# A change to a kernel

A Trainium2 kernel in raw Bass. Each change is traced through the code before it is run; then its result is given, and at the end why.

## The inputs

From the reference program:

~~~python
kernel_name = 'mk_flamingo_gated_d1_seqx_r8_6c934b'
~~~

The reference program's inputs, by name, type and shape:

~~~text
x: float32 [16, 128, 256]
ctx_2048: float32 [16, 128, 256]
mask_Bx1x2048_fk1: float32 [16, 1, 256]
g_xattn: float32 [1]
g_ffn: float32 [1]
L0_xattn_Wq: float32 [128, 128]
L0_xattn_bq: float32 [128]
L0_xattn_Wk: float32 [128, 128]
L0_xattn_bk: float32 [128]
L0_xattn_Wv: float32 [128, 128]
L0_xattn_bv: float32 [128]
L0_ffn_W_gate: float32 [16, 256]
L0_ffn_W_qkv: float32 [768, 256]
~~~

## The kernel

This version passes the check below. Parts that the changes do not touch are left out, as marked.

~~~python
from contextlib import ExitStack
import concourse.bass as bass
from concourse import mybir
F32 = mybir.dt.float32
BF16 = mybir.dt.bfloat16
ALU = mybir.AluOpType
ACT = mybir.ActivationFunctionType
AX = mybir.AxisListType
P = 128
LEVELS = 3
BANK = 512
EPS = 1e-5
NEG = 1000000.0
PAIRS = [(0, 0), (1, 0), (2, 0), (0, 1), (1, 1), (0, 2)]
Q_RUNS = [(0, 0, 3), (3, 0, 2), (5, 0, 1)]
K_RUNS = [(0, 0, 3), (3, 1, 2), (5, 2, 1)]
MAX_ROW = 96
ROWS = MAX_ROW + LEVELS
# ... lines 19 to 25 stand in the diff
        self.c = c
    def __add__(self, n):
        return Batch(self.c + n)
    def times(self, f, extra=0):
        return f * self.c + extra
    def uses(self, f, extra=0, ring=2):
        return f * (self.c // ring) + extra
    @property
    def index(self):
        return self.c
    def slot(self, ring=2):
        return self.c % ring
def reached(eng, semaphore, b, per_batch, extra=0):
    if b.times(per_batch, extra) > 0:
        eng.wait_ge(semaphore, b.times(per_batch, extra))
class Chain:
    def __init__(self, eng, sem):
        self.eng, self.sem, self.n = eng, sem, 0
    def mark(self, instruction):
        instruction.then_inc(self.sem, 1)
        self.n += 1
        return self.n
    def passed(self, mark):
        self.eng.wait_ge(self.sem, mark)
    def __call__(self, instruction):
        self.passed(self.mark(instruction))
def flamingo_kernel(nc, x, ctx_in, mask, g_xattn, g_ffn, Wq, bq, Wk, bk, Wv, bv, W_gate, W_qkv, out):
    B, T, C = x.shape
    H = W_gate.shape[0]
    DX = T // H
    DF = C // H
    PT = C // P
    GROUPS = 4
    HP = H // 2
    NP = len(PAIRS)
    MAX_X = NP * (DX + 1)
    ROWS_X = MAX_X + LEVELS
    assert T == P and C == PT * P and ROWS_X <= HALF and NP * DF == MAX_ROW
# ... lines 64 to 70 stand in the diff
        def sb(name, shape, dt=F32):
            return stack.enter_context(nc.sbuf_tensor(name, shape, dt))
        def sem(name):
            return stack.enter_context(nc.semaphore(name))
        psum = stack.enter_context(nc.psum_tensor("psum", [P, 8, BANK], F32))
        BANK_PV, BANK_A, BANK_B, BANK_C = 4, 5, 6, 7
        bank_max = [0, BANK_A, BANK_B]
# ... lines 78 to 89 left out
        wT = sb("wT", [P, 3, P])
# ... lines 91 to 93 left out
        bv_all = sb("bv_all", [P, P])
        gates_in = sb("gates_in", [P, 2])
        gates = sb("gates", [P, 2])
        mask_rows = sb("mask_rows", [B * PT, P])
        mask_col = sb("mask_col", [P, B * PT])
        mask_gate = sb("mask_gate", [P, B * PT])
        mask_b = sb("mask_b", [B, C])
        aug_f = sb("aug_f", [B, 2, C])
        aug_r = sb("aug_r", [B, 2, C])
        aug_levels = sb("aug_levels", [B, 2, LEVELS, C], BF16)
        wfT = sb("wfT", [P, PT, 3 * C])
        wgT = sb("wgT", [P, PT, H])
        xs = sb("xs", [P, B, C])
        ctx = sb("ctx", [P, RING, C])
        mask_all = sb("mask_all", [P, RING, C])
        stats = sb("stats", [P, 2, 6])
        meanvar = sb("meanvar", [P, 2, 2])
        rstd = sb("rstd", [P, 2, 2])
# ... lines 112 to 115 left out
        qk_levels = sb("qk_levels", [P, 2, 2, LEVELS, C], BF16)
        v_sum = sb("v_sum", [P, PT, P])
        v_cols = sb("v_cols", [P, V_RING, PT, H, 32])
        stacks = sb("stacks", [P, RING, 2, HP, C], BF16)
        qf_stack = sb("qf_stack", [ROWS, RING, H, T], BF16)
        one_rows = sb("one_rows", [LEVELS, HP * C], BF16)
        neg_max = sb("neg_max", [P, 2, 2, HP * PT])
        max_rest = sb("max_rest", [P, 2, HP * PT])
        max_levels = sb("max_levels", [P, 2, LEVELS, HP * PT], BF16)
        max_rows = sb("max_rows", [LEVELS * H * PT, P], BF16)
# ... lines 126 to 137 left out
        qf_lev = sb("qf_lev", [P, LEVELS, PT * T], BF16)
# ... lines 139 to 149 left out
        vf_cols = sb("vf_cols", [P, RING, P // GROUPS])
        kf_stack = sb("kf_stack", [ROWS, RING, T], BF16)
        neg_max_f = sb("neg_max_f", [P, H])
        maxf_rest = sb("maxf_rest", [P, H])
        maxf_levels = sb("maxf_levels", [P, LEVELS * H], BF16)
        maxf_rows = sb("maxf_rows", [LEVELS * H, P], BF16)
# ... lines 156 to 160 left out
        S = {}
        for name in (
            "weights_in bias_in gates_in bv_in maskrow_in mask_in qkv_in "
            "const_ready pool_chain dve_chain fill_ready ones_in causal_ready w_transposed w_copied "
            "wf_transposed wf_copied "
            "bias_ordered bias_mm bias_copied tanh_done aug_ready maskT_mm maskcol_ready aug_written vcols_zero vcols_ready "
            "norm_stats rstd_ready xn_ready qk_mm v_mm qk_copied v_added qk_masked qk_high qk_resid qk_mid qk_low v_ready "
            "scores_max max_taken max_split maxT_mm maxT_copied scores_exp exp_done pv_done pv_copied "
            "outT_mm attn_normed attnT_mm x_updated "
            "f_stats f_rstd f_xn f_xnT_mm f_xnT f_kv_mm f_gq_mm f_logit f_gate_e f_selected f_q_copied f_q_high f_q_resid f_q_mid "
            "f_q_low f_kT_in f_kT_mm f_kT f_scores_max f_max_taken f_max_split f_maxT_mm f_maxT_copied f_scores_exp "
            "f_exp_done f_masked f_pv_done f_pv_copied f_outT_mm f_y_ready f_out_ready"
# ... lines 173 to 201 stand in the diff
        def live(b):
            return 0 <= b.c < B
        def lagged(s, n, lag, per_batch):
            return (s + -1, n - lag + per_batch) if n < lag else (s, n - lag)
        block = stack.enter_context(nc.Block())
# ... lines 207 to 213 stand in the diff
            for n, v in enumerate((bq, bk)):
                sp.dma_start(bias_rows[:, n, :], v.rearrange("(a n) -> a n", a=1)).then_inc(S["bias_in"], DMA)
# ... lines 216 to 229 stand in the diff
                             one_rows[:, :].unsqueeze(1).to_broadcast([LEVELS, RING, HP * C])).then_inc(S["ones_in"], DMA)
            sp.wait_ge(S["aug_ready"], 1)
            for pair, level, n in Q_RUNS:
                sp.dma_start(aug_pairs[:, 0, pair:pair + n], aug_levels[:, 0, level:level + n]).then_inc(S["aug_written"], DMA)
            for pair, level, n in K_RUNS:
                sp.dma_start(aug_pairs[:, 1, pair:pair + n], aug_levels[:, 1, level:level + 1].to_broadcast([B, n, C]))\
                    .then_inc(S["aug_written"], DMA)
            def load_inputs(b):
                if not live(b):
                    return
                reached(sp, S["v_mm"], b, 1, 1 - RING)
                reached(sp, S["qk_masked"], b, 1, 1 - RING)
                sp.dma_start(ctx[:, b.slot(RING), :], ctx_in[b.index]).then_inc(in_loaded[b.slot(RING)], DMA)
                sp.dma_start(mask_all[:, b.slot(RING), :], mask[b.index].to_broadcast([P, C]))\
                    .then_inc(in_loaded[b.slot(RING)], DMA)
                load_x(b.index)
            def write_levels(b):
# ... lines 247 to 277 stand in the diff
                sp.wait_ge(S["maxT_copied"], b.times(1, 1))
                for par in range(2):
                    first = par * HALF + MAX_X
                    sp.dma_start(stacks[first:first + LEVELS, b.slot(RING), 0],
# ... lines 282 to 294 stand in the diff
                if joins(s, 0, 0):
                    causal_step(Batch(s.c - JOIN))
            def write_f_levels(b):
                if not live(b):
                    return
                sp.wait_ge(S["f_q_low"], b.times(1, 1))
                for t in range(PT):
                    n = DF // PT
                    sp.dma_start(qf_levels[b.index][:, t * n:(t + 1) * n].rearrange("l d h c -> (d h) l c"),
                                 qf_lev[:, :, t * T:(t + 1) * T]).then_inc(f_levels_out[b.slot()], DMA)
            def load_f_stack(b):
                if not live(b):
                    return
                sp.wait_ge(f_levels_out[b.slot()], b.uses(PT * DMA, PT * DMA))
                for pair, level, n in Q_RUNS:
                    sp.dma_start(qf_stack[pair * DF:(pair + n) * DF, b.slot(RING), :, :],
                                 qf_levels[b.index][level:level + n].rearrange("l d h c -> (l d) h c"))\
                        .then_inc(f_stack_in[b.slot()], DMA)
            def load_f_max(b):
# ... lines 314 to 316 left out
                sp.dma_start(qf_stack[MAX_ROW:ROWS, b.slot(RING), :, :], maxf_rows[:, :])\
                    .then_inc(f_max_in[b.slot()], DMA)
            def store(b):
# ... lines 320 to 322 left out
                sp.dma_start(out[b.index], xs[:, b.index, :]).then_inc(out_written, DMA)
            def causal_step(s):
                load_f_stack(s + 2)
                load_f_max(s + 1)
                write_f_levels(s + 3)
# ... lines 328 to 334 stand in the diff
        @block.gpsimd
        def _(pool):
            chain = Chain(pool, S["pool_chain"])
            chain(nc.gpsimd.memset(ident[:, :], 0.0))
# ... lines 339 to 343 left out
            def inverse_std(r, ready, signal, b):
                pool.wait_ge(ready, b.times(1, 1))
                nc.gpsimd.tensor_tensor(r[:, 1:2], r[:, 0:1], half_power[:, :], ALU.pow).then_inc(signal, 1)
            def fill_values(first, last):
                pool.wait_ge(S["vcols_zero"], 1 if first == 0 else 2)
                for n in range(first, last):
                    for slot in range(2):
                        view = v_cols[:, n, :, :, :].rearrange("p t (r s j) x -> p (t r) s j x", s=2, j=GROUPS)
                        nc.gpsimd.memset(view[:, :, slot, :, 2 * DX + slot:2 * DX + slot + 1], 1.0)\
                            .then_inc(S["vcols_ready"], 1)
                pool.wait_ge(S["vcols_ready"], 2 * last)
            def fill_causal():
                chain(nc.gpsimd.memset(causal_bf[:, :], 0.0))
                chain(nc.gpsimd.affine_select(out=causal_bf[:, :], in_=causal_bf[:, :], compare_op=ALU.is_ge, fill=-1e30,
                                              base=0, pattern=[[-1, P]], channel_multiplier=1))
                chain(nc.gpsimd.memset(vf_cols[:, :, :], 0.0))
                chain(nc.gpsimd.memset(vf_cols[:, :, DF:DF + 1], 1.0))
                for h in range(H):
# ... lines 362 to 379 stand in the diff
                    pool.wait_ge(S["qk_high"], new.times(2, 2))
                    nc.gpsimd.tensor_tensor(qk_rest[:, :, :], qk_f[:, :, :], levels[:, :, 0, :], ALU.subtract)\
                        .then_inc(S["qk_resid"], 1)
                    pool.wait_ge(S["v_added"], new.times(1, 1))
                    if new.c == 0:
                        pool.wait_ge(S["maskcol_ready"], 1)
                    reached(pool, S["pv_done"], new, 4, 4 - 4 * V_RING)
                    for t in range(PT):
                        for slot in range(2):
                            dst = v_cols[:, new.slot(V_RING), t, :, :].rearrange("p (r s j) x -> p r s j x", s=2, j=GROUPS)
                            src = v_sum[:, t, :].rearrange("p (r s j d) -> p r s j d", s=2, j=GROUPS, d=DX)
                            col = mask_col[:, bass.ds(new.times(PT, t), 1)]
                            last = nc.gpsimd.tensor_tensor(
# ... lines 393 to 403 stand in the diff
                before, new = s + -1, s + 3
                def mask_probs(b, n):
                    pool.wait_ge(S["f_exp_done"], b.times(4, n + 1))
                    part = probs_f[:, b.slot(), n * BANK:(n + 1) * BANK]
# ... lines 408 to 410 left out
                if live(new):
                    inverse_std(rstd_f, S["f_stats"], S["f_rstd"], new)
# ... lines 413 to 422 left out
                if live(before):
                    pool.wait_ge(S["f_y_ready"], before.times(1, 1))
                    nc.gpsimd.tensor_tensor(xs[:, before.index, :], y_f[:, :], xs[:, before.index, :], ALU.add)\
# ... lines 426 to 428 left out
        def _(pe):
# ... lines 430 to 432 left out
            for n in range(3):
                last = nc.tensor.transpose(psum[:, BANK_A, n * P:(n + 1) * P], w_rows[:, n, :], ident[:, :])
            last.then_inc(S["w_transposed"], 1)
# ... lines 436 to 439 left out
            pe.wait_ge(S["w_copied"], 3)
            def turn_mask():
                pe.wait_ge(S["maskrow_in"], DMA)
                nc.tensor.transpose(psum[:, bank_max[0], 0:B * PT], mask_rows[:, :], ident[0:B * PT, 0:B * PT])\
# ... lines 444 to 450 stand in the diff
                mm(psum[:, BANK_C, 0:C], wT[:, 0, :], xn[:, :], start=True, stop=True)
                mm(psum[:, BANK_C, C:2 * C], wT[:, 1, :], ctx[:, b.slot(RING), :], start=True, stop=True)\
                    .then_inc(S["qk_mm"], 1)
            def project_v(b):
                pe.wait_ge(S["qk_copied"], b.times(2, 2))
                for t in range(PT):
                    last = mm(psum[:, BANK_C, t * P:(t + 1) * P], ctx[:, b.slot(RING), t * P:(t + 1) * P], wT[:, 2, :],
                              start=True, stop=True)
# ... lines 459 to 465 stand in the diff
                last = mm(psum[:, bank_max[b.times(H, h) % len(bank_max)], t * C:(t + 1) * C],
                          stacks[first:first + MAX_X, b.slot(RING), 0, h // 2, t * P:(t + 1) * P],
                          stacks[first:first + MAX_X, b.slot(RING), 1, h // 2, :], start=True, stop=True)
                if t == PT - 1:
# ... lines 470 to 476 stand in the diff
                                    max_levels[:, :, :, :].rearrange("p r l x -> p (r l x)"),
                                    ident_bf[:, :]).then_inc(S["maxT_mm"], 1)
            def exp_free(b, h):
                if h == 0:
                    if b.c == 0:
                        pe.wait_ge(S["ones_in"], 2 * DMA)
                    pe.wait_ge(max_in[b.slot()], b.uses(2 * DMA, 2 * DMA))
                reached(pe, S["exp_done"], b, H, h - 1)
            def exp_scores(b, h, t):
                first = h % 2 * HALF
                last = mm(psum[:, bank_exp[h % 2], t * C:(t + 1) * C],
                          stacks[first:first + ROWS_X, b.slot(RING), 1, h // 2, t * P:(t + 1) * P],
                          stacks[first:first + ROWS_X, b.slot(RING), 0, h // 2, :], start=True, stop=True)
                if t == PT - 1:
                    last.then_inc(S["scores_exp"], 1)
            def value_product(b, quad, t):
# ... lines 493 to 498 left out
                for j in range(GROUPS):
                    last = mm(psum[j * 32:(j + 1) * 32, BANK_PV, region * C:(region + 1) * C],
                              v_cols[:, b.slot(V_RING), t, GROUPS * quad + j, :],
# ... lines 502 to 506 left out
            def turn_outputs(b):
                reached(pe, S["x_updated"], b, 1)
                if b.c == B - 1:
# ... lines 510 to 536 left out
            def cross_step(s):
# ... lines 538 to 540 left out
                for h in range(H):
# ... lines 542 to 553 left out
                        b, q = (b + -1, GROUPS - 1) if quad == 0 else (b, quad - 1)
                        if live(b):
                            value_product(b, q, j // 2)
                    if h == 3 and live(s):
                        turn_max(s)
# ... lines 559 to 569 stand in the diff
                            pe.wait_ge(S["wf_copied"], PT + ffn_weights_due(s + -1))
                        turn_outputs(out_b)
                    if h == 6 and live(out_b):
                        turn_back(out_b)
                    if joins(s, h, JOIN_HEAD):
                        causal_step(Batch(s.c - JOIN))
# ... lines 576 to 580 left out
            def f_project_kv(b):
                reached(pe, S["f_selected"], b, 1)
                for c in range(PT):
                    last = mm(psum[:, BANK_A, :], xnT[:, c, :], wfT[:, c, C:3 * C], start=(c == 0), stop=(c == PT - 1))
                last.then_inc(S["f_kv_mm"], 1)
            def f_project_gq(b):
                pe.wait_ge(S["f_xnT"], b.times(1, 1))
                if b.c < 2:
                    pe.wait_ge(S["maxT_copied"], B - 1 + b.c)
# ... lines 590 to 600 left out
            def f_max_scores(b, n):
                if n == 0:
                    pe.wait_ge(S["f_kT"], b.times(1, 1))
                    pe.wait_ge(f_stack_in[b.slot()], b.uses(len(Q_RUNS) * DMA, len(Q_RUNS) * DMA))
                if n == 1:
                    reached(pe, S["f_maxT_copied"], b, 1)
                    if b.c < 2:
                        pe.wait_ge(S["x_updated"], B - 1 + b.c)
                reached(pe, S["f_max_taken"], b, 4, n - 1)
                bank = bank_max_f[n % 2]
                mm(psum[:, bank, :].rearrange("p (h t) -> p h t", h=GROUPS), ident_bf[:, :],
                   causal_bf[:, :].unsqueeze(1).to_broadcast([P, GROUPS, T]), start=True, stop=False,
                   skip_group_check=True)
                for j in range(GROUPS):
                    last = mm(psum[:, bank, j * T:(j + 1) * T],
                              qf_stack[0:MAX_ROW, b.slot(RING), GROUPS * n + j, :],
                              kf_stack[0:MAX_ROW, b.slot(RING), :], start=False, stop=(j == GROUPS - 1),
                              skip_group_check=True)
                last.then_inc(S["f_scores_max"], 1)
            def f_turn_max(b):
                pe.wait_ge(S["f_max_split"], b.times(1, 1))
                nc.tensor.transpose(psum[0:LEVELS * H, bank_max_f[1], 0:P // 2].bitcast(BF16), maxf_levels[:, :],
                                    ident_bf[:, :]).then_inc(S["f_maxT_mm"], 1)
            def f_exp_scores(b, n):
                if n == 0:
                    pe.wait_ge(f_max_in[b.slot()], b.uses(DMA, DMA))
                reached(pe, S["f_exp_done"], b, 4, n - 1)
                mm(psum[:, bank_exp[n % 2], :], kf_stack[:, b.slot(RING), :],
                   qf_stack[:, b.slot(RING), GROUPS * n:GROUPS * (n + 1), :], start=True, stop=True)\
                    .then_inc(S["f_scores_exp"], 1)
            def f_value_product(b):
                pe.wait_ge(S["f_masked"], b.times(4, 4))
                for n in range(GROUPS):
                    last = mm(psum[32 * n:32 * (n + 1), BANK_PV, :], vf_cols[:, b.slot(RING), :],
# ... lines 635 to 642 left out
            def causal_step(s):
                before, nxt, nxt2, new = s + -1, s + 1, s + 2, s + 3
                if s.c == -3:
                    pe.wait_ge(S["causal_ready"], 1)
                    pe.wait_ge(S["max_taken"], H * B)
# ... lines 648 to 666 left out
                if live(nxt2):
                    f_turn_k(nxt2)
            schedule(cross_step, causal_step)
        @block.scalar
# ... lines 671 to 682 stand in the diff
                     bias_rows[:, n, :].rearrange("a (h r d) -> a d r h", r=2, d=DX), scale=scale).then_inc(S["bias_ordered"], 1)
            act.wait_ge(S["bias_mm"], 1)
            for n in range(2):
                copy(bias_col[:, n:n + 1], psum[:, BANK_B, n:n + 1]).then_inc(S["bias_copied"], 1)
            def cross_step(s):
                before = s + -1
                def copy_max(b):
                    act.wait_ge(S["maxT_mm"], b.times(1, 1))
                    if b.c >= 1:
                        last = b + -1
                        act.wait_ge(max_in[last.slot()], last.uses(2 * DMA, 2 * DMA))
                    copy(max_rows[:, :], psum[0:LEVELS * H * PT, BANK_C, 0:P // 2].bitcast(BF16))\
                        .then_inc(S["maxT_copied"], 1)
                def copy_ffn_weights(part):
                    act.wait_ge(S["wf_transposed"], part + 1)
                    if part == 0:
                        for c in range(PT):
                            copy(wfT[:, c, 0:C].rearrange("p (d h) -> p h d", h=H),
                                 psum[:, BANK_D, c * C:(c + 1) * C].rearrange("p (h d) -> p h d", h=H),
                                 scale=FFN_SCALE).then_inc(S["wf_copied"], 1)
                    elif part < 3:
                        copy(wfT[:, :, part * C:(part + 1) * C],
                             psum[:, BANK_D, :].rearrange("p (c o) -> p c o", c=PT)).then_inc(S["wf_copied"], 1)
                    else:
                        copy(wgT[:, :, :], psum[:, BANK_D, 0:PT * H].rearrange("p (c h) -> p c h", c=PT))\
                            .then_inc(S["wf_copied"], 1)
                for h in range(H):
# ... lines 710 to 718 left out
                        copy_max(s)
                    if h == 15 and live(before):
                        act.wait_ge(S["pv_done"], before.times(4, 4))
                        copy(pv_out[:, :], psum[:, BANK_PV, :]).then_inc(S["pv_copied"], 1)
# ... lines 723 to 729 stand in the diff
                                if new.c == 0:
# ... lines 731 to 750 stand in the diff
                        nc.scalar.activation(gates[:, :], gates_in[:, :], ACT.Tanh).then_inc(S["tanh_done"], 1)
                    if joins(s, h, JOIN_HEAD):
                        causal_step(Batch(s.c - JOIN))
            def causal_step(s):
# ... lines 755 to 759 left out
                for n in range(4):
                    if n == 2 and live(new):
                        act.wait_ge(S["f_xnT_mm"], new.times(1, 1))
                        copy(xnT[:, :, :], psum[:, BANK_B, 0:PT * T].rearrange("p (c t) -> p c t", c=PT))\
# ... lines 764 to 768 left out
                if live(new):
                    act.wait_ge(S["f_gq_mm"], new.times(1, 1))
                    reached(act, S["f_q_low"], new, 1)
                    copy(logit[:, :], psum[:, BANK_C, PT * T:PT * T + H])
                    copy(qf_f[:, :], psum[:, BANK_C, 0:PT * T]).then_inc(S["f_q_copied"], 1)
                    act.wait_ge(S["f_q_copied"], new.times(1, 1))
                    if new.c >= 1:
                        last = new + -1
                        act.wait_ge(f_levels_out[last.slot()], last.uses(PT * DMA, PT * DMA))
                    copy(qf_lev[:, 0, :], qf_f[:, :]).then_inc(S["f_q_high"], 1)
                if live(nxt):
                    act.wait_ge(S["f_maxT_mm"], nxt.times(1, 1))
                    if nxt.c >= 1:
                        last = nxt + -1
                        act.wait_ge(f_max_in[last.slot()], last.uses(DMA, DMA))
                    copy(maxf_rows[:, :], psum[0:LEVELS * H, bank_max_f[1], 0:P // 2].bitcast(BF16))\
                        .then_inc(S["f_maxT_copied"], 1)
                if live(s):
                    act.wait_ge(S["f_pv_done"], s.times(1, 1))
                    copy(pvf_out[:, :], psum[:, BANK_PV, :]).then_inc(S["f_pv_copied"], 1)
                if live(new):
                    act.wait_ge(S["f_q_resid"], new.times(1, 1))
                    copy(qf_lev[:, 1, :], qf_rest[:, :]).then_inc(S["f_q_mid"], 1)
                if live(nxt2):
                    act.wait_ge(S["f_kT_mm"], nxt2.times(1, 1))
                    copy(kf_stack[:, nxt2.slot(RING), :], psum[0:ROWS, bank_max_f[0], 0:T // 2].bitcast(BF16))\
                        .then_inc(S["f_kT"], 1)
            schedule(cross_step, causal_step)
        @block.vector
# ... lines 798 to 804 stand in the diff
                chain(v.tensor_scalar(aug_f[:, 1, :], mask_b[:, :], 1.0, NEG, ALU.subtract, ALU.mult))
                chain(v.tensor_copy(aug_levels[:, :, 0, :], aug_f[:, :, :]))
                chain(v.tensor_tensor(aug_r[:, :, :], aug_f[:, :, :], aug_levels[:, :, 0, :], ALU.subtract))
                chain(v.tensor_copy(aug_levels[:, :, 1, :], aug_r[:, :, :]))
# ... lines 809 to 820 left out
            def moments(part, b, st, mv, r, signal, mark=None):
                if part == 0:
                    return chain.mark(v.bn_stats(st, xs[:, b.index, :]))
# ... lines 824 to 828 left out
            def normalise(b, dst, mv, r, signal):
                v.tensor_scalar(dst[:, :], xs[:, b.index, :], mv[:, 0:1], r[:, 1:2], ALU.subtract, ALU.mult)\
                    .then_inc(signal, 1)
            def normalise_outputs(part, b, mark=None):
                rows = psum[:, BANK_D, :].rearrange("p (g j x) -> p g j x", g=2 * PT, j=GROUPS)
                if part == 0:
                    dve.wait_ge(S["outT_mm"], b.times(1, 1))
                    return chain.mark(v.reciprocal(recip[:, :].rearrange("p (g j s) -> p g j s", g=2 * PT, j=GROUPS),
                                                   rows[:, :, :, 2 * DX:2 * DX + 2]))
                chain.passed(mark)
                if part == 1:
                    return chain.mark(v.tensor_tensor(
                        recip_g[:, :].rearrange("p (t n) -> p t n", t=PT), recip[:, :].rearrange("p (t n) -> p t n", t=PT),
                        mask_gate[:, bass.ds(b.times(PT), PT)].unsqueeze(2).to_broadcast([P, PT, 2 * 8]), ALU.mult))
                dst = attn_t[:, :, :].rearrange("p t (r s j d) -> p (t r) s j d", r=2, s=2, j=GROUPS)
                scale = recip_g[:, :].rearrange("p (g j s) -> p g j s", g=2 * PT, j=GROUPS)
                for slot in range(2):
                    last = v.tensor_tensor(dst[:, :, slot, :, :], rows[:, :, :, slot * DX:(slot + 1) * DX],
                                           scale[:, :, :, slot].unsqueeze(3).to_broadcast([P, 2 * PT, GROUPS, DX]),
                                           ALU.mult)
                last.then_inc(S["attn_normed"], 1)
            def cross_step(s):
                out_b, nxt = s + -2, s + 1
                split = stat = norm = None
                def split_part(part, mark):
                    return split_max(part, neg_max[:, s.slot()], [max_levels[:, :, l, :] for l in range(LEVELS)],
                                     max_rest[:, :, :], S["max_split"], mark)
# ... lines 856 to 867 stand in the diff
                for h in range(H):
                    if live(nxt):
                        dve.wait_ge(S["scores_max"], nxt.times(H, h + 1))
                        v.tensor_reduce(out=neg_max[:, nxt.slot(), h % 2, h // 2 * PT:(h // 2 + 1) * PT],
# ... lines 872 to 874 left out
                    if joins(s, h, 12):
                        causal_step(Batch(s.c - JOIN))
                    if h == 0:
                        if live(s):
# ... lines 879 to 893 stand in the diff
                            reached(dve, S["v_ready"], new, 1)
                            v.tensor_tensor(v_sum[:, :, :],
# ... lines 896 to 904 stand in the diff
                        v.tensor_scalar(mask_gate[:, :], mask_col[:, :], gates[:, 0:1], None, ALU.mult)
                    if h == 2 and live(out_b):
                        norm = normalise_outputs(0, out_b)
                        norm = normalise_outputs(1, out_b, norm)
                    if h == 4 and live(out_b):
                        normalise_outputs(2, out_b, norm)
                    if h == 8 and live(out_b):
                        dve.wait_ge(S["attnT_mm"], out_b.times(1, 1))
                        v.tensor_tensor(xs[:, out_b.index, :], psum[:, BANK_D, 0:C], xs[:, out_b.index, :], ALU.add)\
                            .then_inc(S["x_updated"], 1)
            def choose_head(part, mark=None):
# ... lines 916 to 919 left out
                if part == 1:
                    return chain.mark(v.tensor_tensor(rank[:, :], rank[:, :], first_head[:, :], ALU.mult))
# ... lines 922 to 924 left out
            def lay_out_k(part, mark):
                k_rows = kf_rows[:, 0:MAX_ROW].rearrange("p (g d) -> p g d", d=DF)
                kk = kv_one[:, 0, :].unsqueeze(1)
                chain.passed(mark)
                if part == 0:
                    return chain.mark(v.tensor_copy(k_rows[:, 0:3, :], kk.to_broadcast([P, 3, DF])))
                if part == 1:
                    return chain.mark(v.tensor_tensor(kf_rest[:, :, :], kk.to_broadcast([P, 2, DF]), k_rows[:, 0:2, :],
# ... lines 933 to 936 left out
            def finish(part, b, mark=None):
# ... lines 938 to 941 left out
                if part == 1:
                    chain.passed(mark)
                    return chain.mark(v.tensor_scalar(recip_fg[:, :], recip_f[:, :], gates[:, 1:2], None, ALU.mult))
                if part == 2:
                    if b.c + 4 >= B:
                        reached(dve, S["f_out_ready"], b, 1)
                    chain.passed(mark)
                    v.tensor_tensor(y_f[:, :].rearrange("p (g j d) -> p j g d", g=GROUPS, j=GROUPS), rows[:, :, :, 0:DF],
                                    recip_fg[:, :].rearrange("p (j g) -> p j g", j=GROUPS).unsqueeze(3)
                                    .to_broadcast([P, GROUPS, GROUPS, DF]), ALU.mult).then_inc(S["f_y_ready"], 1)
            def causal_step(s):
                before, nxt, nxt2, new = s + -1, s + 1, s + 2, s + 3
                stat = split = kv = gate = head = norm = None
# ... lines 955 to 961 left out
                def split_part(part, mark=None):
                    if live(nxt):
                        return split_max(part, neg_max_f[:, :], [maxf_levels[:, l * H:(l + 1) * H] for l in range(LEVELS)],
                                         maxf_rest[:, :], S["f_max_split"], mark)
                def moments_part(part, mark=None):
                    if live(new):
                        return moments(part, new, stats_f[:, :], meanvar_f[:, :], rstd_f[:, :], S["f_stats"], mark)
# ... lines 969 to 979 left out
                stat = moments_part(0)
# ... lines 981 to 984 left out
                stat = moments_part(1, stat)
# ... lines 986 to 988 left out
                moments_part(2, stat)
# ... lines 990 to 1008 left out
                if live(nxt2):
                    chain.passed(head)
                    dve.wait_ge(S["f_kv_mm"], nxt2.times(1, 1))
                    v.tensor_tensor(kv_sel[:, :, :, :], psum[:, BANK_A, :].rearrange("p (k h d) -> p k h d", k=2, h=H),
                                    chosen[:, :].unsqueeze(1).unsqueeze(3).to_broadcast([P, 2, H, DF]), ALU.mult)\
# ... lines 1014 to 1022 left out
                if live(nxt2):
                    chain.passed(gate)
                    v.tensor_scalar(vf_cols[:, nxt2.slot(RING), 0:DF], kv_one[:, 1, :], gate_sum[:, 1:2], None, ALU.mult)
# ... lines 1026 to 1032 left out
def kernel(**inputs):
# ... lines 1034 to 1039 left out
    for name in _INS:
        a = _np.ascontiguousarray(inputs[name])
        arrays[f"in_{name}"] = a
        args.append(nc.dram_tensor(f"in_{name}", a.shape, _mybir.dt.from_np(a.dtype), kind="ExternalInput").ap())
    x = inputs["x"]
    out = nc.dram_tensor("out", x.shape, _mybir.dt.float32, kind="ExternalOutput").ap()
# ... lines 1046 to 1048 left out
~~~

## The check

Each version is built for the chip and then run in the instruction-level simulator with its race detector on. The run must end, and the outputs must be finite and agree with the reference within bounds. A version can fail by a data race, a semaphore race, a deadlock, NaN or inf, wrong values, a read of memory that it has not written, or a refusal by the build. The simulator fills memory that was never written with NaN and refuses most reads of bytes that still belong to an earlier tile.

## Change 1, to the kernel above

~~~diff
--- before.py
+++ after.py
@@ -19,7 +19,7 @@
 HALF = 64
 RING = 4
 LAG = 11
-V_RING = 5
+V_RING = 6
 DMA = 16
 class Batch:
     def __init__(self, c):
@@ -64,7 +64,7 @@
     assert P // GROUPS >= 2 * DX + 2 and H == GROUPS * GROUPS
     XATTN_SCALE = float(DX) ** -0.5
     FFN_SCALE = float(DF) ** -0.5
-    levels_x = nc.dram_tensor("levels_x", (B, 2, LEVELS, DX, 2, HP, C), BF16).ap()
+    pairs = nc.dram_tensor("pairs", (B, 2, NP, DX, 2, HP, C), BF16).ap()
     aug_pairs = nc.dram_tensor("aug_pairs", (B, 2, NP, C), BF16).ap()
     qf_levels = nc.dram_tensor("qf_levels", (B, LEVELS, DF, H, T), BF16).ap()
     with ExitStack() as stack:
@@ -173,29 +173,30 @@
         ).split():
             S[name] = sem(name)
         in_loaded = [sem(f"in_loaded{i}") for i in range(RING)]
+        x_loaded = [sem(f"x_loaded{i}") for i in range(RING)]
         levels_out = [sem(f"levels_out{i}") for i in range(2)]
-        stack_in = [sem(f"stack_in{i}") for i in range(2)]
+        stack_in = [sem(f"stack_in{i}") for i in range(RING)]
         max_in = [sem(f"max_in{i}") for i in range(2)]
         f_levels_out = [sem(f"f_levels_out{i}") for i in range(2)]
         f_stack_in = [sem(f"f_stack_in{i}") for i in range(2)]
         f_max_in = [sem(f"f_max_in{i}") for i in range(2)]
         out_written = sem("out_written")
         MAX_COLS = LEVELS * HP * PT
-        IN_DMAS = 3
-        STACK_DMAS = 2 * (len(Q_RUNS) + len(K_RUNS) + 2)
+        LEVEL_DMAS = len(Q_RUNS) + len(K_RUNS)
+        STACK_DMAS = 2 + 4
         def schedule(cross_step, causal_step):
-            for s in range(-3, B + 2):
+            for s in range(-4, B + 2):
                 cross_step(Batch(s))
             for s in range(1, B + 1):
                 causal_step(Batch(s))
         def entering(s):
-            return [s + 3] if live(s + 3) else []
+            return [s + 4] if live(s + 4) else []
         JOIN = B + 1
         JOIN_HEAD = 11
         def joins(s, h, place):
             return s.c - JOIN >= -3 and h == (place if s.c - JOIN > -3 or place < JOIN_HEAD else H - 1)
         def moments_due(s):
-            return [s + 4] if live(s + 4) else []
+            return [s + 5] if live(s + 5) else []
         FFN_WEIGHTS = 4
         def ffn_weights_due(s):
             return s.c - FFN_WEIGHTS if 0 <= s.c - FFN_WEIGHTS < 4 else None
@@ -207,7 +208,7 @@
         @block.sync
         def _(sp):
             def load_x(b):
-                sp.dma_start(xs[:, b, :], x[b]).then_inc(in_loaded[b % RING], DMA)
+                sp.dma_start(xs[:, b, :], x[b]).then_inc(x_loaded[b % RING], DMA)
             load_x(0)
             for n, w in enumerate((Wq, Wk, Wv)):
                 sp.dma_start(w_rows[:, n, :], w).then_inc(S["weights_in"], DMA)
@@ -216,14 +217,14 @@
             sp.dma_start(ctx[:, 0, :], ctx_in[0]).then_inc(in_loaded[0], DMA)
             sp.dma_start(mask_all[:, 0, :], mask[0].to_broadcast([P, C])).then_inc(in_loaded[0], DMA)
             sp.dma_start(mask_b[:, :], mask.rearrange("b a c -> (b a) c")).then_inc(S["mask_in"], DMA)
+            sp.dma_start(mask_rows[:, :], mask.rearrange("b a (t p) -> (b a t) p", p=P)).then_inc(S["maskrow_in"], DMA)
             load_x(1)
-            sp.dma_start(mask_rows[:, :], mask.rearrange("b a (t p) -> (b a t) p", p=P)).then_inc(S["maskrow_in"], DMA)
+            sp.dma_start(ctx[:, 1, :], ctx_in[1]).then_inc(in_loaded[1], DMA)
+            sp.dma_start(mask_all[:, 1, :], mask[1].to_broadcast([P, C])).then_inc(in_loaded[1], DMA)
+            sp.dma_start(bv_all[:, :], bv.rearrange("(a n) -> a n", a=1).to_broadcast([P, P])).then_inc(S["bv_in"], DMA)
             for n, v in enumerate((g_xattn, g_ffn)):
                 sp.dma_start(gates_in[:, n:n + 1], v.rearrange("(a n) -> a n", a=1).to_broadcast([P, 1]))\
                     .then_inc(S["gates_in"], DMA)
-            sp.dma_start(ctx[:, 1, :], ctx_in[1]).then_inc(in_loaded[1], DMA)
-            sp.dma_start(mask_all[:, 1, :], mask[1].to_broadcast([P, C])).then_inc(in_loaded[1], DMA)
-            sp.dma_start(bv_all[:, :], bv.rearrange("(a n) -> a n", a=1).to_broadcast([P, P])).then_inc(S["bv_in"], DMA)
             sp.wait_ge(S["fill_ready"], 1)
             for par in range(2):
                 sp.dma_start(stacks[par * HALF + MAX_X:par * HALF + ROWS_X, :, 1, :, :],
@@ -247,31 +248,29 @@
                 if not live(b):
                     return
                 sp.wait_ge(S["qk_low"], b.times(1, 1))
-                sp.dma_start(levels_x[b.index].rearrange("s l d r h c -> (d r h) (s l) c"),
-                             qk_levels[:, b.slot()].rearrange("p s l c -> p (s l) c")).then_inc(levels_out[b.slot()], DMA)
+                for pair, level, n in Q_RUNS:
+                    sp.dma_start(pairs[b.index][0, pair:pair + n].rearrange("n d r h c -> (d r h) n c"),
+                                 qk_levels[:, b.slot(), 0, level:level + n, :]).then_inc(levels_out[b.slot()], DMA)
+                for pair, level, n in K_RUNS:
+                    sp.dma_start(pairs[b.index][1, pair:pair + n].rearrange("n d r h c -> (d r h) n c"),
+                                 qk_levels[:, b.slot(), 1, level:level + 1, :].to_broadcast([P, n, C]))\
+                        .then_inc(levels_out[b.slot()], DMA)
             def load_stack(b):
                 if not live(b):
                     return
-                sp.wait_ge(levels_out[b.slot()], b.uses(DMA, DMA))
+                sp.wait_ge(levels_out[b.slot()], b.uses(LEVEL_DMAS * DMA, LEVEL_DMAS * DMA))
+                if b.c == 0:
+                    sp.wait_ge(S["aug_written"], 2 * LEVELS * DMA)
                 for par in range(2):
                     first = par * HALF
-                    for pair, level, n in Q_RUNS:
-                        sp.dma_start(stacks[first + pair * DX:first + (pair + n) * DX, b.slot(RING), 0]
-                                     .rearrange("p h c -> p (h c)"),
-                                     levels_x[b.index][0, level:level + n, :, par].rearrange("l d h c -> (l d) (h c)"))\
-                            .then_inc(stack_in[b.slot()], DMA)
-                    for pair, level, n in K_RUNS:
-                        sp.dma_start(stacks[first + pair * DX:first + (pair + n) * DX, b.slot(RING), 1]
-                                     .rearrange("p h c -> p (h c)"),
-                                     levels_x[b.index][1, level, :, par].rearrange("d h c -> d (h c)").unsqueeze(0)
-                                     .to_broadcast([n, DX, HP * C])).then_inc(stack_in[b.slot()], DMA)
-                    if b.c == 0 and par == 0:
-                        sp.wait_ge(S["aug_written"], 2 * LEVELS * DMA)
+                    sp.dma_start(stacks[first:first + NP * DX, b.slot(RING)].rearrange("p s h c -> p s (h c)"),
+                                 pairs[b.index][:, :, :, par].rearrange("s n d h c -> (n d) s (h c)"))\
+                        .then_inc(stack_in[b.slot(RING)], DMA)
                     first += NP * DX
                     for side in range(2):
                         sp.dma_start(stacks[first:first + NP, b.slot(RING), side],
                                      aug_pairs[b.index][side].unsqueeze(1).to_broadcast([NP, HP, C]))\
-                            .then_inc(stack_in[b.slot()], DMA)
+                            .then_inc(stack_in[b.slot(RING)], DMA)
             def load_max(b):
                 if not live(b):
                     return
@@ -282,13 +281,18 @@
                                  max_rows[par * MAX_COLS:(par + 1) * MAX_COLS, :])\
                         .then_inc(max_in[b.slot()], DMA)
             def cross_step(s):
+                if s.c < -1:
+                    if s.c < -2:
+                        load_inputs(s + 6)
+                    write_levels(s + 4)
+                    load_stack(s + 4)
                 if s.c >= 0:
                     load_max(s)
-                    load_stack(s + 2)
-                load_inputs(s + 5)
-                write_levels(s + 3)
-                if s.c < -1:
-                    load_stack(s + 3)
+                    if s.c > 0:
+                        load_stack(s + 2)
+                    write_levels(s + 3)
+                if s.c >= -1:
+                    load_inputs(s + 5)
                 if s.c == 1:
                     sp.dma_start(wqkv_rows[:, :, :], W_qkv.rearrange("(n p) c -> p n c", p=P)).then_inc(S["qkv_in"], DMA)
                     sp.dma_start(wgate_rows[:, :], W_gate).then_inc(S["qkv_in"], DMA)
@@ -328,7 +332,7 @@
                 store(s + -1)
             schedule(cross_step, causal_step)
             for i in range(2):
-                sp.wait_ge(levels_out[i], B // 2 * DMA)
+                sp.wait_ge(levels_out[i], B // 2 * LEVEL_DMAS * DMA)
                 sp.wait_ge(f_levels_out[i], B // 2 * PT * DMA)
             sp.wait_ge(S["aug_written"], 2 * LEVELS * DMA)
             sp.wait_ge(out_written, B * DMA)
@@ -362,18 +366,17 @@
                     nc.gpsimd.memset(first_head[:, h:h + 1], float(H - h))
                 nc.gpsimd.memset(kf_rows[:, :], 1.0).then_inc(S["causal_ready"], 1)
             def cross_step(s):
+                if s.c == -4:
+                    fill_values(0, 2)
+                    inverse_std(rstd[:, 0, :], S["norm_stats"], S["rstd_ready"], Batch(0))
                 if s.c == -3:
-                    inverse_std(rstd[:, 0, :], S["norm_stats"], S["rstd_ready"], Batch(0))
-                    nc.gpsimd.memset(one_rows[:, :], 1.0).then_inc(S["fill_ready"], 1)
-                    fill_values(0, V_RING // 2)
-                if s.c == -2:
-                    fill_values(V_RING // 2, V_RING)
+                    fill_values(2, V_RING)
                 if s.c == -1:
                     fill_causal()
                 for new in entering(s):
                     levels = qk_levels[:, new.slot()]
                     pool.wait_ge(S["qk_copied"], new.times(2, 2))
-                    pool.wait_ge(in_loaded[new.slot(RING)], new.uses(IN_DMAS * DMA, IN_DMAS * DMA, RING))
+                    pool.wait_ge(in_loaded[new.slot(RING)], new.uses(2 * DMA, 2 * DMA, RING))
                     nc.gpsimd.tensor_tensor(qk_f[:, :, :], qk_raw[:, :, :],
                                             mask_all[:, new.slot(RING), :].unsqueeze(1).to_broadcast([P, 2, C]),
                                             ALU.mult).then_inc(S["qk_masked"], 1)
@@ -393,11 +396,11 @@
                                 dst[:, :, slot, :, slot * DX:(slot + 1) * DX], src[:, :, slot, :, :],
                                 col.unsqueeze(2).unsqueeze(3).to_broadcast([P, 2, GROUPS, DX]), ALU.mult)
                     last.then_inc(S["v_ready"], 1)
+                    for b in moments_due(s):
+                        inverse_std(rstd[:, b.slot(), :], S["norm_stats"], S["rstd_ready"], b)
                     pool.wait_ge(S["qk_mid"], new.times(2, 2))
                     nc.gpsimd.tensor_tensor(levels[:, :, 2, :], qk_rest[:, :, :], levels[:, :, 1, :], ALU.subtract)\
                         .then_inc(S["qk_low"], 1)
-                for b in moments_due(s):
-                    inverse_std(rstd[:, b.slot(), :], S["norm_stats"], S["rstd_ready"], b)
                 if joins(s, 0, 0):
                     causal_step(Batch(s.c - JOIN))
             def causal_step(s):
@@ -444,7 +447,7 @@
                     .then_inc(S["maskT_mm"], 1)
             def project_qk(b, turned):
                 pe.wait_ge(S["xn_ready"], b.times(1, 1))
-                pe.wait_ge(in_loaded[b.slot(RING)], b.uses(IN_DMAS * DMA, IN_DMAS * DMA, RING))
+                pe.wait_ge(in_loaded[b.slot(RING)], b.uses(2 * DMA, 2 * DMA, RING))
                 if turned:
                     pe.wait_ge(S["maxT_copied"], turned.times(1, 1))
                 reached(pe, S["v_added"], b, 1)
@@ -459,7 +462,7 @@
                 last.then_inc(S["v_mm"], 1)
             def max_free(b, h):
                 if h == 0:
-                    pe.wait_ge(stack_in[b.slot()], b.uses(STACK_DMAS * DMA, STACK_DMAS * DMA))
+                    pe.wait_ge(stack_in[b.slot(RING)], b.uses(STACK_DMAS * DMA, STACK_DMAS * DMA, RING))
                 reached(pe, S["max_taken"], b, H, h + 1 - len(bank_max))
             def max_scores(b, h, t):
                 first = h % 2 * HALF
@@ -470,7 +473,7 @@
                     last.then_inc(S["scores_max"], 1)
             def turn_max(b):
                 pe.wait_ge(S["max_split"], b.times(1, 1))
-                pe.wait_ge(S["v_added"], min(b.c + 3, B))
+                pe.wait_ge(S["v_added"], min(b.c + 4, B))
                 if b.c == B - 1:
                     pe.wait_ge(S["f_q_copied"], 1)
                 nc.tensor.transpose(psum[0:LEVELS * H * PT, BANK_C, 0:P // 2].bitcast(BF16),
@@ -559,11 +562,11 @@
                     if h == 10 and ffn_weights_due(s) is not None:
                         turn_ffn_weights(s, ffn_weights_due(s))
                     for new in entering(s):
-                        if h == 6:
+                        if h == 5:
                             project_qk(new, s if live(s) else None)
-                        if h == 9:
+                        if h == 8:
                             project_v(new)
-                    if h == 7 and s.c == -3:
+                    if h == 7 and s.c == -4:
                         turn_mask()
                     if h == 0 and live(out_b):
                         if ffn_weights_due(s + -1) is not None:
@@ -671,12 +674,6 @@
         def _(act):
             def copy(dst, src, bias=0.0, scale=1.0, function=ACT.Copy):
                 return nc.scalar.activation(dst, src, function, bias=bias, scale=scale)
-            act.wait_ge(S["w_transposed"], 1)
-            for n, scale in enumerate((XATTN_SCALE, 1.0)):
-                copy(wT[:, n, :].rearrange("p (d r h) -> p h r d", r=2, h=HP),
-                     psum[:, BANK_A, n * P:(n + 1) * P].rearrange("p (h r d) -> p h r d", r=2, h=HP), scale=scale)\
-                    .then_inc(S["w_copied"], 1)
-            copy(wT[:, 2, :], psum[:, BANK_A, 2 * P:3 * P]).then_inc(S["w_copied"], 1)
             act.wait_ge(S["bias_in"], 2 * DMA)
             for n, scale in enumerate((XATTN_SCALE, 1.0)):
                 copy(bias_perm[:, n, :].rearrange("a (d r h) -> a d r h", r=2, h=HP),
@@ -723,7 +720,7 @@
                     if h == 12 and ffn_weights_due(s) is not None:
                         copy_ffn_weights(ffn_weights_due(s))
                     for new in entering(s):
-                        n = h - 6
+                        n = h - 5
                         if n in (0, 1):
                             if n == 0:
                                 act.wait_ge(S["qk_mm"], new.times(1, 1))
@@ -731,20 +728,20 @@
                                     act.wait_ge(S["bias_copied"], 2)
                             copy(qk_raw[:, n, :], psum[:, BANK_C, n * C:(n + 1) * C], bias=bias_col[:, n:n + 1],
                                  function=ACT.Identity).then_inc(S["qk_copied"], 1)
-                        n = h - 10
+                        n = h - 9
                         if n in (0, 1):
                             if n == 0:
                                 if new.c >= 2:
                                     last = new + -2
-                                    act.wait_ge(levels_out[last.slot()], last.uses(DMA, DMA))
+                                    act.wait_ge(levels_out[last.slot()], last.uses(LEVEL_DMAS * DMA, LEVEL_DMAS * DMA))
                                 act.wait_ge(S["qk_masked"], new.times(1, 1))
                             copy(qk_levels[:, new.slot(), n, 0, :], qk_f[:, n, :]).then_inc(S["qk_high"], 1)
-                        n = h - 13
+                        n = h - 12
                         if n in (0, 1):
                             if n == 0:
                                 act.wait_ge(S["qk_resid"], new.times(1, 1))
                             copy(qk_levels[:, new.slot(), n, 1, :], qk_rest[:, n, :]).then_inc(S["qk_mid"], 1)
-                    if h == 7 and s.c == -3:
+                    if h == 7 and s.c == -4:
                         act.wait_ge(S["maskT_mm"], 1)
                         copy(mask_col[:, :], psum[:, bank_max[0], 0:B * PT]).then_inc(S["maskcol_ready"], 1)
                         act.wait_ge(S["gates_in"], 2 * DMA)
@@ -798,7 +795,16 @@
         def _(dve):
             chain = Chain(dve, S["dve_chain"])
             v = nc.vector
-            v.memset(v_cols[:, 0:V_RING // 2], 0.0).then_inc(S["vcols_zero"], 1)
+            v.memset(one_rows[:, :], 1.0).then_inc(S["fill_ready"], 1)
+            v.memset(v_cols[:, 0:2], 0.0).then_inc(S["vcols_zero"], 1)
+            def copy_weights():
+                dve.wait_ge(S["w_transposed"], 1)
+                v.tensor_scalar(wT[:, 0, :].rearrange("p (d r h) -> p h r d", r=2, h=HP),
+                                psum[:, BANK_A, 0:P].rearrange("p (h r d) -> p h r d", r=2, h=HP),
+                                XATTN_SCALE, None, ALU.mult).then_inc(S["w_copied"], 1)
+                v.tensor_copy(wT[:, 1, :].rearrange("p (d r h) -> p h r d", r=2, h=HP),
+                              psum[:, BANK_A, P:2 * P].rearrange("p (h r d) -> p h r d", r=2, h=HP)).then_inc(S["w_copied"], 1)
+                v.tensor_copy(wT[:, 2, :], psum[:, BANK_A, 2 * P:3 * P]).then_inc(S["w_copied"], 1)
             def split_mask():
                 dve.wait_ge(S["mask_in"], DMA)
                 v.tensor_copy(aug_f[:, 0, :], mask_b[:, :])
@@ -856,12 +862,12 @@
                 def moments_part(part, b, mark=None):
                     i = b.slot()
                     if part == 0:
-                        dve.wait_ge(in_loaded[b.slot(RING)], b.uses(IN_DMAS * DMA, IN_DMAS * DMA, RING))
+                        dve.wait_ge(x_loaded[b.slot(RING)], b.uses(DMA, DMA, RING))
                     return moments(part, b, stats[:, i, :], meanvar[:, i, :], rstd[:, i, :], S["norm_stats"], mark)
                 if live(s):
                     dve.wait_ge(S["max_taken"], s.times(H, H))
                     split = split_part(0, None)
-                if s.c == -3:
+                if s.c == -4:
                     moments_part(2, Batch(0), moments_part(1, Batch(0), moments_part(0, Batch(0))))
                 if live(s):
                     split = split_part(1, split)
@@ -879,15 +885,15 @@
                             split = split_part(2, split)
                         if live(s):
                             split_part(3, split)
-                    if h in (9, 10, 11):
+                    if h in (5, 6, 7):
                         for b in moments_due(s):
-                            stat = moments_part(h - 9, b, stat)
+                            stat = moments_part(h - 5, b, stat)
                     for new in entering(s):
                         if h == 3:
                             dve.wait_ge(S["rstd_ready"], new.times(1, 1))
                             reached(dve, S["qk_mm"], new, 1)
                             normalise(new, xn, meanvar[:, new.slot(), :], rstd[:, new.slot(), :], S["xn_ready"])
-                        if h == 10:
+                        if h == 9:
                             if new.c == 0:
                                 dve.wait_ge(S["bv_in"], DMA)
                             dve.wait_ge(S["v_mm"], new.times(1, 1))
@@ -896,9 +902,11 @@
                                             psum[:, BANK_C, 0:PT * P].rearrange("p (t o) -> p t o", t=PT),
                                             bv_all[:, :].unsqueeze(1).to_broadcast([P, PT, P]), ALU.add)\
                                 .then_inc(S["v_added"], 1)
-                    if h == 4 and s.c == -3:
+                    if h == 3 and s.c == -4:
+                        copy_weights()
                         split_mask()
-                        v.memset(v_cols[:, V_RING // 2:V_RING], 0.0).then_inc(S["vcols_zero"], 1)
+                    if h == 15 and s.c == -4:
+                        v.memset(v_cols[:, 2:V_RING], 0.0).then_inc(S["vcols_zero"], 1)
                     if h == 4 and s.c == -1:
                         dve.wait_ge(S["maskcol_ready"], 1)
                         dve.wait_ge(S["tanh_done"], 1)
~~~

### Trace

1. The diff, in order.
- `V_RING` goes from 5 to 6, so `v_cols` gets a sixth slot.
- DRAM `levels_x` becomes `pairs (B,2,NP,DX,2,HP,C)`.
- `x_loaded` is new, `stack_in` is per `RING` slot, `IN_DMAS` disappears, `LEVEL_DMAS` = 6 and `STACK_DMAS` = 6.
- The schedule starts at -4, `entering` is s+4 and `moments_due` is s+5.
- SP: prologue reordered; `write_levels`, `load_stack` and `cross_step` reshaped; final wait rescaled.
- Pool: fills split 0..2 and 2..6, `one_rows` memset leaves, `inverse_std` moves before `qk_low`.
- PE: in_loaded counts, stack waits, `turn_max` uses c+4, projections at h = 5 and 8, `turn_mask` at s = -4.
- ACT: weight copies leave, copies move one head earlier.
- DVE: `one_rows` memset, `copy_weights`, moments at h = 5..7, v add at h = 9, second memset at s = -4, h = 15.

2. Shapes. `DX` = 128/16 = 8 and `NP*DF == MAX_ROW` gives DF = 16, so C = 256, PT = 2, HP = 8. A Q run writes `"n d r h c -> (d r h) n c"`, which is [128, n, 256], from `qk_levels[:, slot, 0, level:level+n, :]`. Runs (0,0,3), (3,0,2), (5,0,1) give levels 0,1,2,0,1,0, matching the first members of `PAIRS`. K runs broadcast a size-1 source to n and give 0,0,0,1,1,2, the second members. The DMA destinations name each element once; a repeating source is legal by the Trainium skill's DMA page.

3. `load_stack` reads `pairs[b][:, :, :, par]`, shape (2,6,8,8,256), as `(n d) s (h c)`. The n stride is 8 d strides, so it merges to [48, 2, 2048]. The destination is `stacks[first:first+48, slot]`, also [48, 2, 2048], partitions leading. Aug rows take 48..53 and the ones and max rows 54..56. Nothing overlaps.

4. Counts. `levels_out` receives 3+3 = 6 DMAs per batch; readers wait `uses(96, 96)`, and the end waits B//2*96. `stack_in[slot(4)]` receives 2 stack plus 4 aug = 6; PE waits `uses(96, 96, RING)`. `in_loaded` gets ctx and mask, 32 per use, in the prologue too. `x_loaded` gets 16 per use. All agree.

5. Can another batch's increments satisfy a wait early? For `levels_out`, `load_stack(b)` precedes `write_levels(b+2)` on SP: b = 3 is written at s = 0 and loaded at s = 1, while write(5) comes at s = 2. ACT's wait for b sits before `qk_high` of b+2, hence before `qk_low` of b+2. `x_loaded` for b+4 is issued after `v_mm` reaches b+1, which follows `xn_ready` and thus the moments wait. `in_loaded` for b+4 follows both `v_mm` and `qk_masked`, the two waiters' later signals. `stack_in` for b+4 follows `load_max(b+2)`, after PE passed b. Closed.

6. SP's order. s = -4: inputs 2, write 0, stack 0. s = -3: inputs 3, write 1, stack 1. s = -2: write 2, stack 2. s = -1: inputs 4. s = 0: max 0, write 3, inputs 5. s = 1: max 1, stack 3, write 4, inputs 6. Every batch is written and loaded once, since stack 2 at s = 0 is skipped by `if s.c > 0`.

7. Does the earlier moments wait hang? At s = -4 DVE needs x 1, from the prologue. At -3 it needs x 2, issued before any `qk_low` wait. At -2 it needs x 3, behind `qk_low(0)`. At -1 it needs x 4, behind `qk_low(2)` from Pool's step -2. At middle step s it needs x s+5, behind `maxT_copied(s)` and `qk_low(s+3)` of Pool's step s-1. DVE's final split is at h = 0, before the h = 5 wait. There is no cycle. Pool's moved `inverse_std` sits in the entering loop, but s+5 live implies s+4 live, and batch 0 has its own call.

8. Start-up. DVE fills `one_rows` and signals `fill_ready` first, so SP passes to the ones. `split_mask` at h = 3 follows `normalise(0)`, which needs `rstd_ready` 1. Pool's `fill_values(0, 2)` needs `vcols_zero` 1, DVE's second instruction, then 4 marks against `2 * last` = 4. Slots 2..5 are zeroed at h = 15 of s = -4; Pool's step -3 waits for 2, then for 12 marks. Batch 2 uses slot 2 only in step -2. Closed.

9. `copy_weights`: DVE reads BANK_A in PSUM, legal for VectorE, after `w_transposed`; PE holds at `w_copied` 3 before project and turn work. The scale goes to slice 0 only, as the removed ACT lines did. The ACT wait that went with them guarded only those copies; `bias_copied` keeps its own waits. No two engines meet in BANK_A.

10. Ring of `v_cols`: Pool's wait is 4c + 4 - 24, so batch 6 waits for 4, all of batch 0. With entry one step earlier and one more slot, the distance is unchanged.

11. BANK_C. `turn_max(s)` waits `v_added` at min(s+4, B): the previous step admitted s+3, whose count is s+4. `project_qk` waits `maxT_copied` for s and `v_added` for the previous batch; `project_v` waits `qk_copied`. The head at which ACT calls `copy_max` is left out; it must not be later than 5. `turn_max` at h = 3 fits that, but the line itself is unseen. Entering ends at s = B-5, before `causal_step(-3)` at B-2.

12. Stack reuse: batch 4 enters slot 0 at s = 2 after `maxT_copied` 3, which PE reaches in step 2. `LAG` = 11 suggests exp of batch 0 ends in step 1, though that call is unseen. The `qk_levels`, `qk_f`, `qk_rest` and `v_sum` guards still come before their rewrites. `meanvar` slot (s+5)%2 was last read by `normalise(s+3)` in step s-1, and the `v_mm` that DVE waits for at h = 9 of that step comes behind its `xn_ready`.

13. Space grows by 2*16*32*4 = 4096 bytes per partition; the total cannot be formed.

14. Nothing printed fails. The riskiest new access is `load_stack`'s combined read of `pairs`, closed by `sp.wait_ge(levels_out[b.slot()], b.uses(LEVEL_DMAS * DMA, LEVEL_DMAS * DMA))`. The remaining doubt is the unseen head of `copy_max`. The forecast is that the version passes.

Verdict before the run: it passes the check (chance of passing: 84 in 100).

### Result

The version passed the check. It also gave the right result on a Trainium2 chip.

## Why change 1 passed

A near version failed with a semaphore race:

~~~text
SemaphoreRace: SP (I-121) increments semaphore 194:stack_in0 from 96 to 112 and is not ordered after PE (I-1185)'s wait for it >= 96, which can be met by SP (I-91) (incremented it to 32), SP (I-92) (incremented it to 48), SP (I-93) (incremented it to 64), SP (I-94) (incremented it to 80), SP (I-95) (incremented it to 96) and also by SP (I-92) (incremented it to 48), SP (I-93) (incremented it to 64), SP (I-94) (incremented it to 80), SP (I-95) (incremented it to 96) and this update: on hardware the wait may pass after either.
~~~

From that version to this one:

~~~diff
--- before.py
+++ after.py
@@ -176,5 +176,5 @@
         x_loaded = [sem(f"x_loaded{i}") for i in range(RING)]
         levels_out = [sem(f"levels_out{i}") for i in range(2)]
-        stack_in = [sem(f"stack_in{i}") for i in range(2)]
+        stack_in = [sem(f"stack_in{i}") for i in range(RING)]
         max_in = [sem(f"max_in{i}") for i in range(2)]
         f_levels_out = [sem(f"f_levels_out{i}") for i in range(2)]
@@ -266,10 +266,10 @@
                     sp.dma_start(stacks[first:first + NP * DX, b.slot(RING)].rearrange("p s h c -> p s (h c)"),
                                  pairs[b.index][:, :, :, par].rearrange("s n d h c -> (n d) s (h c)"))\
-                        .then_inc(stack_in[b.slot()], DMA)
+                        .then_inc(stack_in[b.slot(RING)], DMA)
                     first += NP * DX
                     for side in range(2):
                         sp.dma_start(stacks[first:first + NP, b.slot(RING), side],
                                      aug_pairs[b.index][side].unsqueeze(1).to_broadcast([NP, HP, C]))\
-                            .then_inc(stack_in[b.slot()], DMA)
+                            .then_inc(stack_in[b.slot(RING)], DMA)
             def load_max(b):
                 if not live(b):
@@ -463,5 +463,5 @@
             def max_free(b, h):
                 if h == 0:
-                    pe.wait_ge(stack_in[b.slot()], b.uses(STACK_DMAS * DMA, STACK_DMAS * DMA))
+                    pe.wait_ge(stack_in[b.slot(RING)], b.uses(STACK_DMAS * DMA, STACK_DMAS * DMA, RING))
                 reached(pe, S["max_taken"], b, H, h + 1 - len(bank_max))
             def max_scores(b, h, t):
~~~

The easiest place to break is the count on `stack_in`. SP now runs ahead: at s = -4, -3 and -2 it issues `load_stack` for batches 0, 1 and 2, and none of these calls waits for PE to have taken batch 0's stack.

With two semaphores, batches 0 and 2 share `stack_in0`. Each batch adds six increments of 16, so PE's wait for batch 0 is for 96. Batch 2's first DMA can add 16 while one of batch 0's six is still in flight. The near version's message lists exactly that: 96 reached by batch 0's own increments, or by "this update" with one of them missing. PE could then read `stacks` before all of slot 0 has landed.

`stack_in[b.slot(RING)]`, in both increments and in PE's wait with `RING` passed to `uses`, gives batches 0 to 3 a semaphore each. Batch 4 is the next on batch 0's semaphore. Its load at s = 2 follows `load_max(s)` for batch 2, whose `maxT_copied` wait for 3 comes after PE's `turn_max` of batch 2, and so after PE's stack wait for batch 0.

The rule is in the message and in the Trainium skill's DMA page: two DMAs in flight on one semaphore can fill each other's count.

The trace in hindsight. The forecast was right. Step 5 decided it: `stack_in` "for b+4 follows `load_max(b+2)`, after PE passed b" is the ordering that the near version lacks between batches 0 and 2. Step 4's counts hold: six DMAs, 96 per use.

Step 12 is false in "after `maxT_copied` 3, which PE reaches in step 2": ACT makes that increment, in `copy_max`; PE only issues the transpose it waits for.

Step 11 on the head of `copy_max`, step 12 on `LAG` and the exp of batch 0, and step 13's total rested on left-out lines. The pass settles these for the checker, space included; the chip run gave the right result.

To carry over. When a change lets loads run further ahead, check that no later batch's DMA can increment the semaphore while an earlier batch's wait on it is still open, unless that increment is ordered after all the increments which the wait counts; if one can, give the semaphores as many slots as batches in flight, or order the later batch's DMA after the increments which the wait counts.
